# A change to a kernel

A Trainium2 kernel in raw Bass. Each change is traced through the code before it is run; then its result is given, and at the end why.

## The inputs

From the reference program:

~~~python
kernel_name = 'mk_gnn_ffn_d1_gnn_r32_2652e0'
~~~

The reference program's inputs, by name, type and shape:

~~~text
x: float32 [50000, 256]
src: int32 [50000]
dst: int32 [50000]
L0_gnn_W1: float32 [256, 256]
L0_gnn_b1: float32 [256]
L0_gnn_W2: float32 [256, 256]
L0_gnn_b2: float32 [256]
L0_ffn_sW1: float32 [256, 256]
L0_ffn_sb1: float32 [256]
L0_ffn_sW2: float32 [256, 128]
L0_ffn_sb2: float32 [128]
L0_ffn_sW3: float32 [128, 256]
L0_ffn_sb3: float32 [256]
L0_ffn_eW1: float32 [4, 256, 128]
L0_ffn_eb1: float32 [4, 128]
L0_ffn_eW2: float32 [4, 128, 64]
L0_ffn_eb2: float32 [4, 64]
L0_ffn_eW3: float32 [4, 64, 256]
L0_ffn_eb3: float32 [4, 256]
L0_ffn_gW: float32 [256, 4]
L0_ffn_gb: float32 [4]
~~~

## The kernel

This version passes the check below. Parts that the changes do not touch are left out, as marked.

~~~python
from contextlib import ExitStack
import numpy as np
import concourse.bass as bass
from concourse import mybir
F32, F32R, F16, I32 = mybir.dt.float32, mybir.dt.float32r, mybir.dt.float16, mybir.dt.int32
ALU = mybir.AluOpType
ACT = mybir.ActivationFunctionType
AX = mybir.AxisListType
P = 128
N = 50000
E = 50000
D = 256
FT = D // P
GN = 500
NG = N // GN
SP_ = 125
NS = GN // SP_
EQ = 5
CAP = EQ * P
NT = NG * EQ
EP = 125
EC = E // EP
CB = 5
BK = 5
STR = BK * CB
# ... lines 26 to 31 stand in the diff
NEG_UP = 2 ** 15 - HALF_SRC
NX = 4
H1T = 6
H2T = 3
NB3 = 14
NF1 = 4
L1_BANKS = (0, 1, 4, 5, 0, 1)
# ... lines 39 to 45 stand in the diff
        def sb(name, shape, dt, c=ctx):
            return c.enter_context(nc.sbuf_tensor(name, shape, dt))
        bank = [ctx.enter_context(nc.psum_tensor(f"bank{b}", [P, 512], F32)) for b in range(8)]
        ident_sb = sb("ident_sb", [P, P], F32)
        iota_sb = sb("iota_sb", [P, GN], F32)
        bias12 = sb("bias12", [P, NS, D], F32)
        bl1_sb = sb("bl1_sb", [P, H1T], F32)
        bl2_sb = sb("bl2_sb", [P, H2T], F32)
        gb_sb = sb("gb_sb", [P, NX], F32)
        tie_sb = sb("tie_sb", [P, NX, NX], F32)
        half_neg = sb("half_neg", [P, EQ], F32)
        ones_r = sb("ones_r", [P, 8], F32R)
        zeros_r = sb("zeros_r", [P, 8], F32R)
        w1_hl = sb("w1_hl", [P, 2, FT, D], F32R)
        w2_hl = sb("w2_hl", [P, 2, FT, D], F32R)
        wl1_hl = sb("wl1_hl", [P, 2, FT, H1T * P], F32R)
        wl2_hl = sb("wl2_hl", [P, 2, 6, P], F32R)
        wl3_hl = sb("wl3_hl", [P, 2, H2T, D], F32R)
        gw_hl = sb("gw_hl", [P, 2, FT, 8], F32R)
        b3_r = sb("b3_r", [NB3, D], F32R)
        selg_r = sb("selg_r", [NB3, 2, P], F32R)
        src_of_slot = sb("src_of_slot", [P, NT], I32)
        col_of_slot = sb("col_of_slot", [P, NT], F32)
        rounds_sb = sb("rounds_sb", [1, 1], I32)
        s_passed = sem("lone_waits_passed")
        def wait_alone(eng, on, value):
            eng.wait_ge(on, value)
            if not isinstance(value, int):
                eng.sem_inc(s_passed, 1)
        s_w = sem("weights_loaded")
        s_cst = sem("constants_loaded")
        s_edge_in = sem("edges_loaded")
        s_bs = sem("bias_ready")
        with ExitStack() as c0:
            stage = {}
            parts = (("w1", w1t, w1_hl, 1), ("w2", w2t, w2_hl, 1), ("wl1", wl1, wl1_hl, 1),
                     ("wl2", wl2, wl2_hl, 1), ("wl3", wl3, wl3_hl, 1))
            for nm, ap, hl, _ in parts:
                stage[nm] = sb("st_" + nm, [P, *hl.shape[2:]], F32, c0)
            st_gw = sb("st_gw", [P, FT, NX], F32, c0)
            st_b3 = sb("st_b3", [NB3, D], F32, c0)
            st_b3b = sb("st_b3b", [NB3, D], F32, c0)
            st_sel = sb("st_sel", [NB3, 3, P], F32, c0)
            st_b = sb("st_b", [P, 2, D], F32, c0)
            b3_hi = sb("b3_hi", [NB3, D], F32R, c0)
            b3_lo = sb("b3_lo", [NB3, D], F32, c0)
            s_hi = sem("weight_high_ready")
            s_lo = sem("weight_low_ready")
            with nc.Block() as block:
                @block.sync
                def _(sp):
                    for nm, ap, _, _ in parts:
                        sp.dma_start(stage[nm][:], ap).then_inc(s_w, 16)
                    sp.dma_start(st_gw[:], gw).then_inc(s_w, 16)
                    sp.dma_start(st_b3[:], b3).then_inc(s_w, 16)
                    sp.dma_start(st_sel[:], selg).then_inc(s_w, 16)
                    sp.dma_start(st_b[:], b12.partition_broadcast(P)).then_inc(s_w, 16)
                    sp.dma_start(ident_sb[:], ident).then_inc(s_cst, 16)
                    sp.dma_start(iota_sb[:], iota).then_inc(s_cst, 16)
                    sp.dma_start(bl1_sb[:], bl1).then_inc(s_cst, 16)
                    sp.dma_start(bl2_sb[:], bl2).then_inc(s_cst, 16)
                    sp.dma_start(gb_sb[:], gb.partition_broadcast(P)).then_inc(s_cst, 16)
                    sp.dma_start(tie_sb[:], tie).then_inc(s_cst, 16)
                @block.vector
                def _(dve):
                    dve.wait_ge(s_w, 16 * 9)
                    n = 0
                    for nm, _, hl, _ in parts:
                        dve.tensor_copy(hl[:, 0], stage[nm][:]).then_inc(s_hi, 1)
                        n += 1
                        dve.wait_ge(s_hi, n)
                        dve.tensor_tensor(hl[:, 1], stage[nm][:], hl[:, 0].bitcast(F32),
                                          ALU.subtract).then_inc(s_lo, 1)
                    dve.tensor_copy(gw_hl[:, 0, :, 0:NX], st_gw[:]).then_inc(s_hi, 1)
                    dve.tensor_copy(gw_hl[:, 1, :, 0:NX], st_gw[:]).then_inc(s_hi, 1)
                    dve.memset(gw_hl[:, 1, :, NX:8].bitcast(F32), 0.0).then_inc(s_lo, 1)
                    dve.wait_ge(s_hi, n + 2)
                    dve.tensor_tensor(gw_hl[:, 0, :, NX:8], st_gw[:],
                                      gw_hl[:, 0, :, 0:NX].bitcast(F32),
                                      ALU.subtract).then_inc(s_lo, 1)
                    dve.tensor_copy(b3_hi[:], st_b3[:]).then_inc(s_hi, 1)
                    dve.wait_ge(s_hi, n + 3)
                    dve.tensor_tensor(b3_lo[:], st_b3[:], b3_hi[:].bitcast(F32),
                                      ALU.subtract).then_inc(s_hi, 1)
                    dve.wait_ge(s_hi, n + 4)
                    dve.tensor_scalar(st_b3b[:], b3_lo[:], st_sel[:, 2, 1:2], None,
                                      ALU.mult).then_inc(s_hi, 1)
                    dve.wait_ge(s_hi, n + 5)
                    dve.scalar_tensor_tensor(out=b3_r[:], in0=b3_hi[:].bitcast(F32),
                                             scalar=st_sel[:, 2, 0:1], in1=st_b3b[:],
                                             op0=ALU.mult, op1=ALU.add).then_inc(s_lo, 1)
                    dve.tensor_copy(selg_r[:], st_sel[:, 0:2]).then_inc(s_lo, 1)
                    for s in range(NS):
                        dve.tensor_tensor(bias12[:, s], st_b[:, 0], st_b[:, 1],
                                          ALU.add).then_inc(s_bs, 1)
                    dve.memset(half_neg[:], -0.5).then_inc(s_bs, 1)
# ... lines 142 to 151 stand in the diff
            t0 = sb("t0", [EP, EC], F32, c1)
            t1 = sb("t1", [EP, EC], F32, c1)
            t2 = sb("t2", [EP, EC], F32, c1)
            grp = sb("grp", [EP, EC], F32, c1)
            grp16 = sb("grp16", [EP, EC], F16, c1)
            src_pat = sb("src_pat", [EP, EC], I32, c1)
            src_val = sb("src_val", [EP, EC], F32, c1)
            col16 = sb("col16", [EP, EC], F16, c1)
            rank = sb("rank", [EP, EC], F32, c1)
            slot16 = sb("slot16", [EP, EC], F16, c1)
            tcol = sb("tcol", [EP, EC], F32, c1)
            tmax = sb("tmax", [1, 4], F32, c1)
# ... lines 164 to 180 stand in the diff
            s_rank = sem("ranks_ready")
            def dve_steps(dve):
                count = [0]
                def step(ins):
                    ins.then_inc(s_c, 1)
                    count[0] += 1
                    dve.wait_ge(s_c, count[0])
                return step
            with nc.Block() as block:
                @block.sync
                def _(sp):
                    sp.dma_start(ei[:, 0], src).then_inc(s_edge_in, 16)
# ... lines 193 to 203 stand in the diff
                    step(dve.tensor_copy(ef[:], ei[:]))
# ... lines 205 to 211 stand in the diff
                            oh[:, a], grp16[:, a].unsqueeze(2).to_broadcast([EP, STR, NG]),
                            io16[0:EP, 0:NG].unsqueeze(1).to_broadcast([EP, STR, NG]),
                            ALU.is_equal).then_inc(s_oh, 1)
                    step(dve.scalar_tensor_tensor(out=t1[:], in0=grp[:], scalar=-float(GN),
                                                  in1=ef[:, 0], op0=ALU.mult, op1=ALU.add))
                    step(dve.tensor_scalar(t0[:], t1[:], 1.0 / NS, -0.375, ALU.mult, ALU.add))
                    step(dve.tensor_scalar(t2[:], t0[:], RND, RND, ALU.add, ALU.subtract))
                    step(dve.scalar_tensor_tensor(out=t0[:], in0=t2[:], scalar=-float(NS),
                                                  in1=t1[:], op0=ALU.mult, op1=ALU.add))
                    step(dve.tensor_scalar(t1[:], t0[:], float(SP_), 1.0, ALU.mult, ALU.add))
                    step(dve.tensor_tensor(col16[:], t1[:], t2[:], ALU.add))
                    step(dve.tensor_scalar(t0[:], ef[:, 1], HALF_SRC - 0.5, float(NEG_UP),
                                           ALU.is_gt, ALU.mult))
                    step(dve.tensor_tensor(t1[:], t0[:], ef[:, 1], ALU.add))
                    step(dve.tensor_scalar(t2[:], t1[:], float(F16_LO), None, ALU.add))
                    step(dve.tensor_copy(src_pat[:], t2[:]))
                    step(dve.tensor_copy(src_val[:], src_pat[:].bitcast(F16)[:, 0:2 * EC:2]))
                    dve.wait_ge(s_base, 1)
                    for s_ in range(STR):
# ... lines 231 to 246 stand in the diff
                            dve.wait_ge(s_prod, it * BK + (BK + b + 1))
# ... lines 248 to 254 stand in the diff
                                oh[:, bass.ds(it * STR + b * CB, CB)], ALU.mult)\
                               .then_inc(s_prod, 1)
                            if b:
# ... lines 258 to 264 stand in the diff
                                           ALU.subtract))
                    step(dve.tensor_copy(rounds_sb[:], tmax[:, 2:3]))
                @block.tensor
                def _(pe):
# ... lines 269 to 277 stand in the diff
                    with pe.Fori(0, NIT - 2) as it:
                        pe.wait_ge(s_oh, it + 2)
                        for b in range(BK):
                            totals(it + 1, b, False, False)
# ... lines 282 to 313 stand in the diff
            cols1 = sb("cols1", [EP, UNR, CB, NT], F16, c1)
            tpat = sb("tpat", [P, NT], I32, c1)
            tsrc = sb("tsrc", [P, NT], F32, c1)
            tneg = sb("tneg", [P, NT], F32, c1)
            rank_r = sb("rank_r", [EP, EC], F32, c1)
            class TableSems:
                def __init__(self, tag, ahead):
                    self.ahead = ahead
                    self.step = sem(tag + "table_step")
                    self.row1 = sem(tag + "slot_onehots_ready")
                    self.rowv = sem(tag + "slot_sources_ready")
                    self.rowc = sem(tag + "slot_columns_ready")
                    self.col = sem(tag + "table_onehots_ready")
                    self.added = sem(tag + "table_chunks_added")
                    self.sums = sem(tag + "table_sums_done")
                    self.out = sem(tag + "table_written")
            NB = NTI * UNR
            def table_vector(dve, T, r, rk):
                steps = [0]
                def step(ins):
                    ins.then_inc(T.step, 1)
                    steps[0] += 1
                    if steps[0] < 7:
                        dve.wait_ge(T.step, r * 7 + steps[0])
                    else:
                        wait_alone(dve, T.step, r * 7 + 7)
                step(dve.tensor_scalar(t0[:], rk[:], 1.0 / P, -0.498, ALU.mult, ALU.add))
                step(dve.tensor_scalar(t1[:], t0[:], RND, RND, ALU.add, ALU.subtract))
                step(dve.scalar_tensor_tensor(out=t0[:], in0=t1[:], scalar=-float(P),
                                              in1=rk[:], op0=ALU.mult, op1=ALU.add))
                step(dve.tensor_scalar(t2[:], t1[:], 0.0, None, ALU.is_lt))
                step(dve.scalar_tensor_tensor(out=tcol[:], in0=t1[:], scalar=EQ - 0.5, in1=t2[:],
                                              op0=ALU.is_gt, op1=ALU.add))
                step(dve.scalar_tensor_tensor(out=slot16[:], in0=tcol[:], scalar=1000.0,
                                              in1=t0[:], op0=ALU.mult, op1=ALU.add))
                step(dve.scalar_tensor_tensor(out=tcol[:], in0=grp[:], scalar=float(EQ),
                                              in1=t1[:], op0=ALU.mult, op1=ALU.add))
                with dve.Fori(0, NTI) as it:
                    for u in range(UNR):
                        at = it * (UNR * CB) + u * CB
                        dve.wait_ge(T.added, r * (NB + UNR) + it * UNR + (u + 1))
                        dve.tensor_tensor(
                            rows1[:, u],
                            slot16[:, bass.ds(at, CB)].unsqueeze(2).to_broadcast([EP, CB, P]),
                            io16[0:EP, 0:P].unsqueeze(1).to_broadcast([EP, CB, P]),
                            ALU.is_equal).then_inc(T.row1, 1)
                        for j in range(CB):
                            ins = dve.tensor_scalar(cols1[:, u, j], io16[0:EP, 0:NT],
                                                    tcol[:, bass.ds(at + j, 1)], None,
                                                    ALU.is_equal)
                        ins.then_inc(T.col, 1)
                def last(ins, k):
                    ins.then_inc(T.out, 1)
                    dve.wait_ge(T.out, r * 9 + (k + T.ahead))
                dve.wait_ge(T.sums, r + 1)
                dve.tensor_copy(col_of_slot[:], bank[1][:, 0:NT]).then_inc(T.out, 1)
                last(dve.memset(tpat[:], 0), 2)
                last(dve.tensor_copy(tpat[:].bitcast(F16)[:, 0:2 * NT:2], bank[0][:, 0:NT]), 3)
                last(dve.tensor_copy(tsrc[:], tpat[:]), 4)
                last(dve.tensor_scalar(tneg[:], tsrc[:], 2.0 ** 15 - 0.5, -float(NEG_UP),
                                       ALU.is_gt, ALU.mult), 5)
                last(dve.scalar_tensor_tensor(out=tsrc[:], in0=tsrc[:], scalar=1.0 - F16_LO,
                                              in1=tneg[:], op0=ALU.add, op1=ALU.add), 6)
                last(dve.tensor_scalar(tneg[:], col_of_slot[:], 0.5, None, ALU.is_gt), 7)
                last(dve.tensor_tensor(tsrc[:], tsrc[:], tneg[:], ALU.mult), 8)
                dve.tensor_scalar(src_of_slot[:], tsrc[:], -1.0, None, ALU.add).then_inc(T.out, 1)
            def table_pool(pool, T, r):
                with pool.Fori(0, NTI) as it:
                    for u in range(UNR):
                        at = it * (UNR * CB) + u * CB
                        pool.wait_ge(T.row1, r * NB + it * UNR + (u + 1))
                        pool.tensor_tensor(
                            rowsv[:, u, 1], rows1[:, u],
                            col16[:, bass.ds(at, CB)].unsqueeze(2)
                            .to_broadcast([EP, CB, P]), ALU.mult).then_inc(T.rowc, 1)
            def table_scalar(act, T, r):
                with act.Fori(0, NTI) as it:
                    for u in range(UNR):
                        act.wait_ge(T.row1, r * NB + it * UNR + (u + 1))
                        for j in range(CB):
                            ins = act.activation(
                                rowsv[:, u, 0, j], rows1[:, u, j], ACT.Copy,
                                scale=src_val[:, bass.ds(it * (UNR * CB) + (u * CB + j), 1)])
                        ins.then_inc(T.rowv, 1)
            def table_tensor(pe, T, r):
# ... lines 399 to 404 left out
                with pe.Fori(0, NTI) as it:
                    for u in range(UNR):
                        n = r * NB + it * UNR + (u + 1)
                        pe.wait_ge(T.col, n)
                        for v, ready in ((0, T.rowv), (1, T.rowc)):
                            pe.wait_ge(ready, n)
                            for j in range(CB):
# ... lines 412 to 418 left out
            with ExitStack() as cx:
# ... lines 420 to 432 left out
                R = {n: sem("more_" + n) for n in
                     "zeros cleared slots gathered stats rstd vector split sums out added".split()}
                with nc.Block() as block:
                    @block.sync
                    def _(sp):
                        rounds = sp.value_load(rounds_sb[0:1, 0:1], min_val=1, max_val=E // CAP + 1)
                        with sp.If(rounds > 1):
                            sp.wait_ge(R["zeros"], 2)
                            with sp.Fori(0, NG) as g:
                                sp.dma_start(agg_x[bass.ds(g, 1)][0],
                                             r_sum[:].rearrange("p f n -> p (f n)"))\
                                  .then_inc(R["cleared"], 16)
                                sp.dma_start(cnt_x[bass.ds(g, 1)][0], r_cnt[:])\
                                  .then_inc(R["cleared"], 16)
                            sp.wait_ge(R["cleared"], 32 * NG)
                    @block.gpsimd
                    def _(pool):
                        rounds = pool.value_load(rounds_sb[0:1, 0:1], min_val=1,
                                                 max_val=E // CAP + 1)
                        with pool.If(rounds > 1):
                            pool.wait_ge(R["cleared"], 32 * NG)
                            with pool.Fori(0, rounds - 1) as r:
                                table_pool(pool, TX, r)
                                wait_alone(pool, TX.out, r * 9 + 10)
                                with pool.Fori(0, NG) as g:
                                    n = r * NG + g
# ... lines 459 to 476 left out
                                    pool.dma_start(agg_x[bass.ds(g, 1)][0],
                                                   r_sum[:].rearrange("p f n -> p (f n)"),
                                                   accum_op=ALU.add).then_inc(R["added"], 16)
                                    pool.dma_start(cnt_x[bass.ds(g, 1)][0], r_cnt[:],
# ... lines 481 to 483 left out
                    def _(dve):
                        rounds = dve.value_load(rounds_sb[0:1, 0:1], min_val=1,
                                                max_val=E // CAP + 1)
                        with dve.If(rounds > 1):
                            dve.memset(r_sum[:], 0.0).then_inc(R["zeros"], 1)
                            dve.memset(r_cnt[:], 0.0).then_inc(R["zeros"], 1)
# ... lines 490 to 493 left out
                            with dve.Fori(0, rounds - 1) as r:
                                dve.tensor_scalar(rank_r[:], rank_r[:], -float(CAP), None,
                                                  ALU.add).then_inc(R["split"], 1)
                                dve.wait_ge(R["split"], r * (NG + 1) + 3)
                                table_vector(dve, TX, r, rank_r)
                                with dve.Fori(0, NG) as g:
                                    n = r * NG + g
                                    steps = [0]
                                    def step(ins, k=1):
                                        ins.then_inc(R["vector"], 1)
                                        steps[0] += 1
                                        if k:
                                            dve.wait_ge(R["vector"], n * VS + steps[0])
# ... lines 507 to 515 left out
                                    for q in range(EQ):
                                        step(dve.tensor_scalar(
                                            r_rows[:, q, :], r_rows[:, q, :], r_mv[:, q, 0:1],
                                            r_rstd[:, q:q + 1], ALU.subtract, ALU.mult))
# ... lines 520 to 538 left out
                    def _(pe):
                        rounds = pe.value_load(rounds_sb[0:1, 0:1], min_val=1,
                                               max_val=E // CAP + 1)
                        with pe.If(rounds > 1):
                            with pe.Fori(0, rounds - 1) as r:
                                table_tensor(pe, TX, r)
                                with pe.Fori(0, NG) as g:
                                    n = r * NG + g
# ... lines 547 to 580 left out
        with ExitStack() as c2:
# ... lines 582 to 634 left out
            s_more = sem("more_sums_loaded")
            s_agf = sem("all_sums_ready")
            x_v = x.rearrange("(g p s) d -> g p s d", p=SP_, s=NS)
            out_v = out.rearrange("(g p s) d -> g p s d", p=SP_, s=NS)
            s_x = [sem(f"x_loaded{h}") for h in range(2)]
            s_rows = [sem(f"rows_gathered{h}") for h in range(2)]
            s_store = [sem(f"out_stored{h}") for h in range(2)]
# ... lines 642 to 650 left out
            S = {n: sem(n) for n in names}
            class G:
# ... lines 653 to 657 left out
                def at(self):
# ... lines 659 to 679 left out
            def gather(pool, g):
# ... lines 681 to 683 left out
                pool.tensor_copy(slots[g.h][:], src_of_slot[:, bass.ds(g.at() * EQ, EQ)])\
# ... lines 685 to 699 left out
            def edges_vector_nb(dve, g):
                dve.wait_ge(S["e_rstd_ready"], g.n(1, 1))
                dve.scalar_tensor_tensor(out=e_nb[:], in0=e_mv[:, :, 0], scalar=-1.0,
                                         in1=e_rstd[:], op0=ALU.mult,
                                         op1=ALU.mult).then_inc(S["e_nb_ready"], 1)
            def edges_pool_oh(pool, g):
                if g.c:
                    pool.wait_ge(S["e_oh_ready"], g.n(EQ))
                pool.tensor_copy(cols[:], col_of_slot[:, bass.ds(g.at() * EQ, EQ)])\
# ... lines 709 to 725 left out
            def edges_scalar_hi(act, g):
# ... lines 727 to 729 left out
                act.copy(e_hi[:], rows[g.h][:]).then_inc(S["e_hi_ready"], 1)
# ... lines 731 to 753 left out
            def ln1_vector_nb(dve, g):
                dve.wait_ge(S["l1_rstd_ready"], g.n(1, 1))
                dve.scalar_tensor_tensor(out=ln[1]["nb"][:], in0=ln[1]["mv"][:, :, 0], scalar=-1.0,
                                         in1=ln[1]["rstd"][:], op0=ALU.mult,
                                         op1=ALU.mult).then_inc(S["l1_nb_ready"], 1)
# ... lines 759 to 771 left out
            def to_hi(act, dst, g, f, b, done, ready):
                act.wait_ge(S[done], g.n(2 if done != "agg_done" else 3, f + 1))
                act.copy(dst[:, f, :], bank[b][:, 0:GN]).then_inc(S[ready], 1)
# ... lines 775 to 905 left out
            def step_scalar(act, i, more, front, back, prep):
                g, p = i + 1, i + 2
                def ag_high(f):
                    if f == 0 and g.c:
                        act.wait_ge(S["gnn_done"], g.n(2))
                    if more:
                        act.wait_ge(s_agf, g.n(FT, f + 1))
                        act.copy(ag_hi[:, f, :], agf_sb[:, f, :]).then_inc(S["agg_hi_ready"], 1)
# ... lines 914 to 920 left out
                if front:
                    ag_high(1)
                    if not more:
                        act.wait_ge(S["agg_done"], g.n(3, 3))
                        act.copy(cnt_sb[:], bank[6][0:8, 0:GN]).then_inc(S["cnt_ready"], 1)
                if back:
                    act.wait_ge(S["lg_done"], i.n(1, 1))
                    act.copy(lgT_sb[:], bank[7][0:8, 0:GN]).then_inc(S["lgT_ready"], 1)
# ... lines 929 to 939 left out
                def h1_high(t):
# ... lines 941 to 943 left out
                    act.copy(h1_hi[:, t, :], h1f[t % NF1][:]).then_inc(S["h1_hi_ready"], 1)
                if back:
# ... lines 946 to 957 left out
                    act.copy(wT_r[:], bank[6][0:NB3, 0:GN]).then_inc(S["wT_ready"], 1)
                if prep:
                    edges_scalar_norm(act, p)
                if back:
# ... lines 962 to 967 left out
                    def h2_high(t):
# ... lines 969 to 974 left out
                        act.copy(h2_hi[:, t, :], h2f[t][:]).then_inc(S["h2_hi_ready"], 1)
# ... lines 976 to 984 left out
            def gates_vector(dve, i):
                own = [0]
                NGS = 13
                def step(ins):
                    ins.then_inc(S["gates_own"], 1)
                    own[0] += 1
                    dve.wait_ge(S["gates_own"], i.n(NGS, own[0]))
# ... lines 992 to 994 left out
                dve.tensor_reduce(z[:], lg, AX.X, ALU.add).then_inc(S["gate_step"], 1)
# ... lines 996 to 999 left out
                step(dve.tensor_reduce(g1[:], z[:], AX.X, ALU.max))
# ... lines 1001 to 1003 left out
                step(dve.tensor_reduce(g1[:], ga[:], AX.X, ALU.add))
                step(dve.reciprocal(g2[:], g1[:]))
                r = g2[:].unsqueeze(2).to_broadcast(b4)
                step(dve.tensor_tensor(ga[:], ga[:], r, ALU.mult))
# ... lines 1008 to 1013 left out
                step(dve.tensor_reduce(grank[:], gpair[:], AX.X, ALU.add))
                dve.wait_ge(S["exp_ready"], i.n(2, 2))
                step(dve.scalar_tensor_tensor(out=gd[:], in0=grank[:], scalar=1.5, in1=gy[:],
                                              op0=ALU.is_lt, op1=ALU.mult))
                step(dve.tensor_reduce(g1[:], gd[:], AX.X, ALU.add))
# ... lines 1019 to 1021 left out
                step(dve.tensor_tensor(gd[:], gd[:], r, ALU.mult))
# ... lines 1023 to 1028 left out
            def graph_vector(dve, g, j):
# ... lines 1030 to 1035 left out
                for s in (2 * j, 2 * j + 1):
                    dve.scalar_tensor_tensor(
# ... lines 1038 to 1040 left out
                        op0=ALU.mult, op1=ALU.add).then_inc(S["x1_ready"], 1)
# ... lines 1042 to 1047 left out
            def step_vector(dve, i, more, front, back, prep):
# ... lines 1049 to 1106 left out
                def gated(t):
                    dve.wait_ge(S["gate_bc_done"], i.n(2, t + 1))
                    dve.wait_ge(S["h2_relu_ready"], i.n(H2T, t + 1))
                    dve.tensor_tensor(h2f[t][:], h2f[t][:], bank[6 + t][:, 0:GN],
                                      ALU.mult).then_inc(S["h2_gated"], 1)
# ... lines 1112 to 1135 left out
                if front:
# ... lines 1137 to 1139 left out
                    for s in range(NS):
                        dve.tensor_scalar(x1n_sb[:, s, :], x1_sb[g.h][:, s, :],
                                          L["mv"][:, s, 0:1], L["rstd"][:, s:s + 1],
                                          ALU.subtract, ALU.mult).then_inc(S["x1n_ready"], 1)
# ... lines 1144 to 1152 left out
            def load_x(sp, g):
# ... lines 1154 to 1157 left out
                sp.dma_start(x_sb[g.h][:], x_v[bass.ds(g.at(), 1)][0] if not isinstance(g.k, int)
                             else x_v[g.at()]).then_inc(s_x[g.h], 16)
            def load_more(sp, g):
# ... lines 1161 to 1163 left out
                at = bass.ds(g.at(), 1)
                if isinstance(g.k, int):
                    at = slice(g.at(), g.at() + 1)
                sp.dma_start(more_sb[:].rearrange("p f n -> p (f n)"), agg_x[at][0])\
                  .then_inc(s_more, 16)
                sp.dma_start(more_cnt[:], cnt_x[at][0]).then_inc(s_more, 16)
            def step_sync(sp, i, more, back, load):
                if load:
                    load_x(sp, i + 3)
                if more and (not isinstance(i.k, int) or i.c + 2 < NG):
                    load_more(sp, i + 2)
                if back:
                    sp.wait_ge(S["out_ready"], i.n(2, 2))
                    sp.dma_start(out_v[bass.ds(i.at(), 1)][0] if not isinstance(i.k, int)
                                 else out_v[i.at()], out_sb[i.h][:]).then_inc(s_store[i.h], 16)
# ... lines 1179 to 1189 left out
            def steps(run, eng):
                run(eng, G(0, -1))
                run(eng, G(0, 0))
                run(eng, G(0, 1))
                run(eng, G(0, 2))
                with eng.Fori(0, (NG - 6) // 2) as k:
                    run(eng, G(k, 3))
                    run(eng, G(k, 4))
                for c in range(NG - 3, NG):
                    run(eng, G(0, c))
            def flags(i):
                if not isinstance(i.k, int):
                    return dict(front=True, back=True, prep=True, load=True)
                return dict(front=i.c + 1 < NG, back=i.c >= 0, prep=i.c + 2 < NG,
                            load=i.c + 3 < NG)
# ... lines 1205 to 1210 left out
            with nc.Block() as block:
                @block.sync
                def _(sp):
                    def program(more):
# ... lines 1215 to 1218 left out
                        def run(e, i):
                            f = flags(i)
                            step_sync(e, i, more, f["back"], f["load"])
                        steps(run, sp)
                        for h in range(2):
                            sp.wait_ge(s_store[h], 16 * (NG // 2))
                    either(sp, program)
                @block.gpsimd
                def _(pool):
                    pool.wait_ge(S["rows_cleared"], 2)
                    gather(pool, G(0, 0))
                    gather(pool, G(0, 1))
                    layernorm_pool(pool, G(0, 0), 0, e_mv, "e", EQ)
                    edges_pool_oh(pool, G(0, 0))
                    layernorm_pool(pool, G(0, 0), 1, ln[1]["mv"], "l1", NS)
                    xb_pool(pool, G(0, 0))
                    def run(e, i):
                        f = flags(i)
                        step_pool(e, i, f["front"], f["prep"], f["load"])
                    steps(run, pool)
                @block.vector
                def _(dve):
                    for h in range(2):
                        dve.memset(rows[h][:], 0.0).then_inc(S["rows_cleared"], 1)
                    dve.memset(wst[:], 1.0).then_inc(S["rows_cleared"], 1)
                    dve.wait_ge(S["rows_cleared"], 3)
                    def program(more):
                        p = G(0, 0)
                        edges_vector_a(dve, p)
                        ln1_vector_a(dve, p)
                        edges_vector_nb(dve, p)
                        ln1_vector_nb(dve, p)
                        edges_vector_lo(dve, p)
                        def run(e, i):
                            f = flags(i)
                            step_vector(e, i, more, f["front"], f["back"], f["prep"])
                        steps(run, dve)
                    either(dve, program)
                @block.scalar
                def _(act):
                    def program(more):
                        edges_scalar_norm(act, G(0, 0))
                        edges_scalar_hi(act, G(0, 0))
                        ln1_scalar(act, G(0, 0))
                        def run(e, i):
                            f = flags(i)
                            step_scalar(e, i, more, f["front"], f["back"], f["prep"])
                        steps(run, act)
                    either(act, program)
                @block.tensor
                def _(pe):
                    def run(e, i):
                        f = flags(i)
                        step_tensor(e, i, f["front"], f["back"])
                    steps(run, pe)
def _rows(a):
    return np.ascontiguousarray(a)
def kernel(**inputs):
    import concourse.bacc as bacc
    from concourse.bass_utils import run_bass_kernel_spmd
    v = {k: np.asarray(a) for k, a in inputs.items()}
    f = "L0_ffn_"
    def tiles(w):
        return _rows(w.reshape(w.shape[0] // P, P, w.shape[1]).transpose(1, 0, 2))
    e1 = v[f + "eW1"]
    l1 = np.concatenate([e1[e] for e in range(NX)] + [v[f + "sW1"]], axis=1)
    e2 = v[f + "eW2"]
    half = np.zeros_like(e2[0])
    l2 = np.stack([np.concatenate([e2[e], half] if e % 2 == 0 else [half, e2[e]], axis=1)
                   for e in range(NX)] + [v[f + "sW2"][0:P], v[f + "sW2"][P:2 * P]], axis=1)
    l3 = np.concatenate([v[f + "eW3"].reshape(NX * 64, D), v[f + "sW3"]], axis=0)
    b1 = np.concatenate([v[f + "eb1"].reshape(-1), v[f + "sb1"]]).reshape(H1T, P).T
    b2 = np.concatenate([v[f + "eb2"].reshape(-1), v[f + "sb2"]]).reshape(H2T, P).T
    b3 = np.concatenate([v[f + "eb3"]] * 3 + [v[f + "sb3"][None]] * 2, axis=0)
    selg = np.zeros((NB3, 3, P), np.float32)
    for e in range(NX):
        for k in range(2):
            selg[k * NX + e, e // 2, (e % 2) * 64:(e % 2) * 64 + 64] = 1
    low = np.array([0] * 8 + [1] * 4 + [0, 1])
    selg[:, 2, 0] = 1 - low
    selg[:, 2, 1] = low
# ... lines 1300 to 1305 stand in the diff
        "b12": np.stack([v["L0_gnn_b1"], v["L0_gnn_b2"]]),
# ... lines 1307 to 1313 stand in the diff
    }
    nc = bacc.Bacc("TRN2", target_bir_lowering=False, num_devices=1)
    arrays, args = {}, {}
    for name, a in named.items():
        a = _rows(a)
        arrays["in_" + name] = a
        args[name] = nc.dram_tensor("in_" + name, a.shape, mybir.dt.from_np(a.dtype),
                                    kind="ExternalInput").ap()
    out = nc.dram_tensor("out", (N, D), F32, kind="ExternalOutput").ap()
    agg_x = nc.dram_tensor("agg_x", (NG, P, FT * GN), F32, kind="Internal").ap()
    cnt_x = nc.dram_tensor("cnt_x", (NG, 8, GN), F32, kind="Internal").ap()
    build(nc, out=out, agg_x=agg_x, cnt_x=cnt_x, **args)
    return run_bass_kernel_spmd(nc, [arrays], core_ids=[0]).results[0]["out"]
~~~

## The check

Each version is built for the chip and then run in the instruction-level simulator with its race detector on. The run must end, and the outputs must be finite and agree with the reference within bounds. A version can fail by a data race, a semaphore race, a deadlock, NaN or inf, wrong values, a read of memory that it has not written, or a refusal by the build. The simulator fills memory that was never written with NaN and refuses most reads of bytes that still belong to an earlier tile. The race detector takes semaphore waits and drains, with what follows from them, as order. Queue order serves between TensorE's matmuls and transposes, except in the row-tile case below; on another engine it does not order a compute instruction's write after an earlier compute instruction's read, whatever the distance. It also counts as data races, when nothing orders them, two engines on one PSUM bank and 32-partition quadrant, reads included; two matmuls from different row tiles of one tiling mode into one bank and quadrant; and two Pool instructions in which different Q7 cores both read or both write the same 16 partitions, the cores being counted from each operand's start partition. A wait on an engine's compute instruction covers its earlier compute instructions. Most reads of SBUF or PSUM bytes last written under another tensor's name are refused, padding included.

## Change 1, to the kernel above

~~~diff
--- before.py
+++ after.py
@@ -26,6 +26,7 @@
 NIT = EC // STR
 UNR = 4
 NTI = EC // (UNR * CB)
+LR = 96
 LOW = 32
 F16_LO = 1024
 HALF_SRC = 25000
@@ -39,7 +40,7 @@
 EPS = 1e-5
 RND = 12582912.0
 def build(nc, x, src, dst, w1t, w2t, b12, wl1, bl1, wl2, bl2, wl3, b3, gw, gb,
-          ident, upper16, iota16, iota, selg, tie, out, agg_x, cnt_x):
+          ident, bases16, upper16, iota16, iota, selg, tie, out, agg_x, cnt_x):
     with ExitStack() as ctx:
         def sem(name):
             return ctx.enter_context(nc.semaphore(name))
@@ -142,10 +143,10 @@
                     dve.memset(ones_r[:].bitcast(F32), 1.0).then_inc(s_bs, 1)
                     dve.memset(zeros_r[:].bitcast(F32), 0.0).then_inc(s_bs, 1)
         with ExitStack() as c1:
-            up16 = sb("up16", [EP, EP], F16, c1)
+            up16 = sb("up16", [EP, EP + 1], F16, c1)
+            base16 = sb("base16", [EP + 1, EP + 1], F16, c1)
             io16 = sb("io16", [P, GN], F16, c1)
-            ones16 = sb("ones16", [EP, EP], F16, c1)
-            units_row = sb("units_row", [1, EP], F16, c1)
+            ones16 = sb("ones16", [EP, EP + 1], F16, c1)
             zero16 = sb("zero16", [EP, GN], F16, c1)
             ei = sb("ei", [EP, 2, EC], I32, c1)
             ef = sb("ef", [EP, 2, EC], F32, c1)
@@ -164,17 +165,16 @@
             c_oh = ExitStack()
             oh = sb("oh", [EP, EC, NG], F16, c_oh)
             prod = sb("prod", [EP, BK, CB, NG], F32, c_oh)
-            base = sb("base", [1, STR + 1, NG], F32, c_oh)
-            base_t = sb("base_t", [1, STR, NG], F32, c_oh)
-            base_hi = sb("base_hi", [1, STR, NG], F16, c_oh)
-            run16 = sb("run16", [1, STR, NG], F16, c_oh)
+            base = sb("base", [EP + 1, STR + 1, NG], F32, c_oh)
+            base_t = sb("base_t", [EP + 1, STR, NG], F32, c_oh)
+            base_hi = sb("base_hi", [EP + 1, STR, NG], F16, c_oh)
+            run16 = sb("run16", [EP + 1, STR, NG], F16, c_oh)
             s_c = sem("sort_step")
             s_c0 = sem("sort_constants_loaded")
             s_oh = sem("group_onehots_ready")
             s_one = sem("ones_ready")
             s_tot = sem("stream_totals_ready")
             s_base = sem("stream_bases_ready")
-            s_next = sem("next_prefix_in_psum")
             s_run = sem("running_prefix_ready")
             s_pre = sem("prefix_in_psum")
             s_prod = sem("prefix_selected")
@@ -193,11 +193,11 @@
                     sp.dma_start(ei[:, 1], dst).then_inc(s_edge_in, 16)
                     sp.dma_start(io16[:], iota16).then_inc(s_c0, 16)
                     sp.dma_start(up16[:], upper16).then_inc(s_c0, 16)
+                    sp.dma_start(base16[:], bases16).then_inc(s_c0, 16)
                 @block.vector
                 def _(dve):
                     step = dve_steps(dve)
                     dve.memset(ones16[:], 1.0).then_inc(s_one, 1)
-                    dve.memset(units_row[:], float(LOW)).then_inc(s_one, 1)
                     dve.memset(zero16[:], 0.0).then_inc(s_one, 1)
                     dve.memset(base[:, 0], 0.0).then_inc(s_base, 1)
                     dve.wait_ge(s_edge_in, 32)
@@ -205,7 +205,7 @@
                     step(dve.tensor_scalar(t0[:], ef[:, 0], 1.0 / GN, -0.499, ALU.mult, ALU.add))
                     step(dve.tensor_scalar(grp[:], t0[:], RND, RND, ALU.add, ALU.subtract))
                     step(dve.tensor_copy(grp16[:], grp[:]))
-                    dve.wait_ge(s_c0, 32)
+                    dve.wait_ge(s_c0, 48)
                     for k in range(NIT):
                         a = slice(k * STR, (k + 1) * STR)
                         dve.tensor_tensor(
@@ -231,16 +231,17 @@
                         dve.wait_ge(s_tot, s_ // CB + 1)
                         dve.tensor_tensor(
                             base[:, s_ + 1], base[:, s_],
-                            bank[s_ // CB][0:1, (s_ % CB) * NG:(s_ % CB + 1) * NG],
+                            bank[s_ // CB][0:EP + 1, (s_ % CB) * NG:(s_ % CB + 1) * NG],
                             ALU.add).then_inc(s_base, 1)
                         dve.wait_ge(s_base, s_ + 2)
                     step(dve.tensor_scalar(base_t[:], base[:, 0:STR], 1.0 / LOW, -0.49,
                                            ALU.mult, ALU.add))
                     step(dve.tensor_scalar(base_hi[:], base_t[:], RND, RND, ALU.add,
                                            ALU.subtract))
-                    dve.scalar_tensor_tensor(out=run16[:], in0=base_hi[:], scalar=-float(LOW),
-                                             in1=base[:, 0:STR], op0=ALU.mult,
-                                             op1=ALU.add).then_inc(s_run, BK)
+                    dve.tensor_copy(run16[0:LR], base_hi[0:LR]).then_inc(s_base, 1)
+                    dve.scalar_tensor_tensor(out=run16[LR:EP + 1], in0=base_hi[LR:EP + 1],
+                                             scalar=-float(LOW), in1=base[LR:EP + 1, 0:STR],
+                                             op0=ALU.mult, op1=ALU.add).then_inc(s_run, BK)
                     dve.nop().then_inc(s_prod, BK)
                     with dve.Fori(0, NIT) as it:
                         def selected(b):
@@ -248,7 +249,7 @@
                             dve.tensor_reduce(rank[:, bass.ds(it * STR + b * CB, CB)], prod[:, b],
                                               AX.X, ALU.add).then_inc(s_rank, 1)
                         for b in range(BK):
-                            dve.wait_ge(s_pre, it * BK + (b + 1))
+                            dve.wait_ge(s_run, it * BK + (BK + b + 1))
                             dve.tensor_tensor(
                                 prod[:, b],
                                 bank[b][0:EP, 0:CB * NG].rearrange("p (c g) -> p c g", c=CB),
@@ -258,7 +259,7 @@
                                 selected(b - 1)
                         selected(BK - 1)
                     dve.wait_ge(s_rank, NIT * BK)
-                    step(dve.tensor_reduce(tmax[:, 0:1], base[:, STR], AX.X, ALU.max))
+                    step(dve.tensor_reduce(tmax[:, 0:1], base[0:1, STR], AX.X, ALU.max))
                     step(dve.tensor_scalar(tmax[:, 1:2], tmax[:, 0:1], 1.0 / CAP, 0.4995,
                                            ALU.mult, ALU.add))
                     step(dve.tensor_scalar(tmax[:, 2:3], tmax[:, 1:2], RND, RND, ALU.add,
@@ -269,9 +270,9 @@
                     def onehots(at):
                         return oh[:, bass.ds(at, CB)].rearrange("p c g -> p (c g)")
                     def totals(k, b, first, last):
-                        return pe.matmul(bank[b][0:1, 0:CB * NG], ones16[:, 0:1],
+                        return pe.matmul(bank[b][0:EP + 1, 0:CB * NG], ones16[:],
                                          onehots(k * STR + b * CB), start=first, stop=last)
-                    pe.wait_ge(s_one, 3)
+                    pe.wait_ge(s_one, 2)
                     pe.wait_ge(s_oh, 1)
                     for b in range(BK):
                         totals(0, b, True, False)
@@ -282,32 +283,27 @@
                     pe.wait_ge(s_oh, NIT)
                     for b in range(BK):
                         totals(NIT - 1, b, False, True).then_inc(s_tot, 1)
-                    pe.wait_ge(s_c0, 32)
+                    pe.wait_ge(s_c0, 48)
+                    pe.wait_ge(s_base, STR + 2)
                     with pe.Fori(0, NIT) as it:
                         for b in range(BK):
                             n = it * BK + b
                             at = it * STR + b * CB
                             run = run16[:, b * CB:(b + 1) * CB].rearrange("p c g -> p (c g)")
-                            high = base_hi[:, b * CB:(b + 1) * CB].rearrange("p c g -> p (c g)")
-                            o = bank[b][0:EP, 0:CB * NG]
+                            o = bank[b][0:EP + 1, 0:CB * NG]
                             pe.wait_ge(s_prod, n + 1)
                             pe.wait_ge(s_run, n + 1)
-                            pe.matmul(o, ones16[0:1, :], run, start=True, stop=False)
-                            pe.matmul(o, units_row[:], high, start=False, stop=False)
+                            pe.matmul(o, base16[:], run, start=True, stop=False)
                             pe.matmul(o, up16[:], onehots(at), start=False,
                                       stop=True).then_inc(s_pre, 1)
-                            o = bank[BK + b % 3][0:EP, 0:CB * NG]
-                            pe.wait_ge(s_run, n + (BK - 1))
-                            pe.matmul(o, ones16[0:1, :], run, start=True, stop=False)
-                            pe.matmul(o, ones16[:], onehots(at), start=False,
-                                      stop=True).then_inc(s_next, 1)
                 @block.scalar
                 def _(act):
                     with act.Fori(0, NIT) as it:
                         for b in range(BK):
-                            act.wait_ge(s_next, it * BK + (b + 1))
-                            act.copy(run16[:, b * CB:(b + 1) * CB].rearrange("p c g -> p (c g)"),
-                                     bank[BK + b % 3][0:1, 0:CB * NG]).then_inc(s_run, 1)
+                            act.wait_ge(s_pre, it * BK + (b + 1))
+                            act.copy(run16[LR:EP + 1, b * CB:(b + 1) * CB]
+                                     .rearrange("p c g -> p (c g)"),
+                                     bank[b][LR:EP + 1, 0:CB * NG]).then_inc(s_run, 1)
             c_oh.close()
             rows1 = sb("slot_oh", [EP, UNR, CB, P], F16, c1)
             rowsv = sb("slot_val", [EP, UNR, 2, CB, P], F16, c1)
@@ -1300,6 +1296,9 @@
     tie = np.zeros((P, NX, NX), np.float32)
     for e in range(NX):
         tie[:, e, :e] = -1.1754944e-38
+    bases16 = np.zeros((EP + 1, EP + 1), np.float16)
+    bases16[0, :EP] = LOW
+    bases16[EP, :] = 1
     named = {
         "x": v["x"], "src": v["src"].reshape(EP, EC), "dst": v["dst"].reshape(EP, EC),
         "w1t": tiles(v["L0_gnn_W1"].T), "w2t": tiles(v["L0_gnn_W2"].T),
@@ -1307,7 +1306,8 @@
         "wl1": tiles(l1), "bl1": b1, "wl2": l2, "bl2": b2, "wl3": tiles(l3), "b3": b3,
         "gw": tiles(v[f + "gW"]), "gb": v[f + "gb"],
         "ident": np.eye(P, dtype=np.float32),
-        "upper16": np.triu(np.ones((EP, EP)), 1).astype(np.float16),
+        "bases16": bases16,
+        "upper16": np.triu(np.ones((EP, EP + 1)), 1).astype(np.float16),
         "iota16": np.tile(np.arange(GN), (P, 1)).astype(np.float16),
         "iota": np.tile(np.arange(1, GN + 1), (P, 1)).astype(np.float32),
         "selg": selg, "tie": tie,
~~~

### Trace

1. Hunks in order.
- `LR = 96`; `build` gains `bases16`.
- `up16`, `ones16` become [125, 126]; new `base16` [126, 126] F16; `units_row` goes.
- `base`, `base_t`, `base_hi`, `run16` grow from 1 to 126 partitions; `s_next` goes.
- Third DMA on `s_c0`; waits 32 → 48 on DVE and PE.
- `units_row` memset goes; `s_one` wait 3 → 2.
- Base sums read `bank[..][0:126]`.
- `run16[0:96]` gets `base_hi` (increments `s_base`); `run16[96:126]` gets the low part (`s_run` += 5).
- The DVE product waits on `s_run` instead of `s_pre`.
- `tmax` reads `base[0:1, STR]`.
- `totals` writes 126 partitions.
- PE adds `wait_ge(s_base, STR + 2)`, one matmul with `base16`, no banks 5 to 7.
- ACT waits on `s_pre`, copies `bank[b][96:126]` to `run16[96:126]`.
- Host: `bases16`, wider `upper16`.

2. Constants: EC = 400, STR = 25, NIT = 16, NG = 100, CB·NG = 500 columns, inside one 512-column bank.

3. Space. A tile on one partition already reserves its bytes on all partitions, so the four grown tiles cost nothing more. `base16` adds 252 bytes, `units_row` frees 250, `up16` and `ones16` add 2 each. Growth is negligible.

4. Load counts. `io16`, `up16`, `base16` give 48 on `s_c0`, and both waiters ask for the full 48. `ones16` and `zero16` give `s_one` = 2, which the PE waits for. Shapes: `np.triu(np.ones((EP, EP + 1)), 1)` is [125, 126] and `bases16` is [126, 126], matching their tiles.

5. Totals. `ones16[:]` is K = 125, M = 126; the one-hots have 125 partitions; the output is `bank[b][0:126, 0:500]`. The `start=True` matmul at k = 0 covers four quadrants of bank b, one group per bank. All 126 rows hold the same column totals. `dve.memset(base[:, 0], 0.0)` now covers 126 partitions, so `base[:, s_ + 1]` reads written bytes on every row. One input is in PSUM, one in SBUF, both from partition 0.

6. Is `s_base` = 27 met by one increment only? Memset gives 1; the 25 adds give 26, each followed by `wait_ge(s_base, s_ + 2)`, the last at 26. The `tensor_copy(run16[0:LR], ...)` gives 27 = STR + 2. All come from DVE. It reads `base_hi` after the `step` wait on that write. The PE wait at 27 also puts the DVE's reads of the totals before the first `start=True` overwrite of those banks.

7. The low part. Operands `run16[96:126]`, `base_hi[96:126]`, `base[96:126, 0:25]` span 30 partitions, all starting at partition 96, a quadrant start. The Trainium skill, VectorE: DVE Perf Modes, says the compiler refuses a `scalar_tensor_tensor` whose SBUF inputs start at different partitions; here both start at 96 and the scalar is an immediate. The neighbour before it writes partitions 0 to 95 of `run16`, disjoint bytes, and both only read `base_hi`. Together they write all 126 rows under the name `run16`, so the K = 126 read meets no NaN that a zero weight would spread.

8. Values. `matmul(o, base16, run)` gives out[m] = 32·run[0] + run[125] for m < 125, and out[125] = run[125], since `bases16[0, :EP] = LOW` stops before column 125 and `bases16[EP, :] = 1`. Row 0 of `run16` is `base_hi` and ACT never overwrites it, as ACT writes only from 96. The second matmul adds Σ over p < m of the one-hots; column 125 of `upper16` is 1 for all p = 0..124, so row 125 receives run[125] plus the full column total. That equals the removed matmul pair `ones16[0:1]·run + ones16·onehots`. The rank rows equal the old low + 32·high + prefix.

9. Do rows 96 to 124 spoil the sum? ACT copies whole prefixes (32·hi + low + partial) into F16 rows 96 to 124. Their weights in `base16` are zero, so only finiteness matters. A prefix is at most E = 50000, below the F16 maximum of 65504; rounding is harmless at weight zero. Row 125 holds the low part plus one stream's counts, at most 31 + 16·125 = 2031, exact in F16 and the same range as before.

10. Running `s_run` by hand. It starts at 5; ACT's copy n (n = 5·it + b) raises it to n + 6.
- PE trip n waits `s_run` ≥ n + 1. n = 0..4: met by the initial 5. n = 5: needs 6, copy 0, which wrote slot b = 0 and read bank 0. n = 79: needs 80, copy 74, slot 4.
- ACT n waits `s_pre` ≥ n + 1, posted by the second matmul of trip n. The Trainium skill, PSUM — Partial Sum Buffer, states that matmuls start and complete in program order, so the first matmul's read of `run16` slot b is over before ACT overwrites it.
- DVE n waits `s_run` ≥ it·5 + 5 + b + 1 = n + 6: n = 0 needs 6, n = 42 needs 48, n = 79 needs 85 = 5 + 80, the final value. Each is exactly copy n.

11. Do DVE and ACT meet in one bank and quadrant? Both now read bank b, quadrant 3 (DVE 0:125, ACT 96:126), and reads against reads count. The wait of step 10 puts product n after copy n. In the other direction, copy n + 5 follows matmul n + 5, which follows `wait_ge(s_prod, n + 6)`, product n (`s_prod` starts at 5). The chain PE n → ACT n → DVE n → PE n + 5 serialises the bank, and it also carries the dropped `s_pre` wait for DVE.

12. Do the two producers of `s_run` race? ACT's first increment follows `s_pre` ≥ 1, which follows PE's `s_run` ≥ 1, met only by DVE's +5. So the +5 lands first, and every later value has one source.

13. Deadlock. DVE n needs ACT n, which needs PE n, which needs product n − 5 and copy n − 5. `selected(b - 1)` waits on the DVE's own earlier product. Every such chain leads back to a smaller n, with n < 5 fed by the initial increments. The write of `prod[:, b]` after the earlier reduce involves lines 258 onward only as printed unchanged; PE still gates it through the same `s_prod` count.

14. Removed block. With it go `wait_ge(s_run, n + (BK - 1))`, `s_next` and ACT's wait on it; they guarded banks 5 to 7, now unused here. ACT's write to `run16[96:126]` after DVE's initial write is ordered by the chain of step 12. `base[0:1, STR]` matches the one partition of `tmax` and was written before the wait at 26. No use of `units_row` or `s_next` remains in the printed lines.

15. Weighing. Counts agree, every read row has a writer, values reproduce the old sums, and no cycle forms. The riskiest new access is the pair of ACT and DVE reads of quadrant 3 of `bank[b]`, closed by `dve.wait_ge(s_run, it * BK + (BK + b + 1))` and, for the next round, by `pe.wait_ge(s_prod, n + 1)`. The version is expected to pass.

Verdict before the run: it passes the check (chance of passing: 88 in 100).

### Result

The version passed the check.

## Why change 1 passed

A near version failed with a data race:

~~~text
PsumBankConflict: PSUM bank conflict (core 0): DVE READ(bank0) and the earlier Activation READ(bank0) both use PSUM bank 0, partitions 96-127, and nothing orders them: the earlier instruction is Activation instruction #1 and engine DVE is only synchronized with Activation instructions through #0.
Prior Instruction I-545 : ACT TensorCopy wait:S[prefix_in_psum]>=R[Activation_tmp_542] out=[dt.float16@run16_set+240000:[[2500, 30], [1, 500]]] in=[dt.float32@bank0_set+49152:[[512, 30], [1, 500]]]  update:S[running_prefix_ready]++1
[cut]
~~~

From that version to this one:

~~~diff
--- before.py
+++ after.py
@@ -250,5 +250,5 @@
                                               AX.X, ALU.add).then_inc(s_rank, 1)
                         for b in range(BK):
-                            dve.wait_ge(s_pre, it * BK + (b + 1))
+                            dve.wait_ge(s_run, it * BK + (BK + b + 1))
                             dve.tensor_tensor(
                                 prod[:, b],
~~~

The change moves the running count into row 125 of `bank[b]`, so ACT now copies `bank[b][LR:EP + 1, 0:CB * NG]` (partitions 96 to 125) while DVE reads `bank[b][0:EP, 0:CB * NG]` (partitions 0 to 124). Both touch the quadrant 96-127 of one bank. Before the change ACT read `bank[BK + b % 3]`, so DVE's wait on `s_pre` was enough.

The rule is in the check and in the Trainium skill, PSUM — Partial Sum Buffer: two engines on one bank and quadrant collide, reads against reads included. Message and skill page agree.

The line that holds is `dve.wait_ge(s_run, it * BK + (BK + b + 1))`. `s_run` starts at 5 and copy n raises it to n + 6, the value waited for, so product n follows copy n. The next copy from that bank follows through `pe.wait_ge(s_prod, n + 1)` and `s_pre`.

The near version kept `dve.wait_ge(s_pre, it * BK + (b + 1))`, the same value ACT waits for, so nothing orders the two reads. The message names that pair: I-545, ACT waiting on `prefix_in_psum` and reading 30 partitions of bank 0, against a DVE read "only synchronized with Activation instructions through #0". The pass is a simulator result; the chip was not run.

The trace in hindsight. The forecast was right, by the right cause: steps 10 and 11 named the pair in the near version's message and the wait that orders it. One reason, in step 13, is false by the printed code, though the run does not depend on it.

Step 13 said that PE gates the write of `prod[:, b]` after the earlier reduce through `s_prod`; PE's wait covers product n, not the reduce that follows it. What orders the write is the wait in `selected`: reduce n precedes product n + 2 on DVE, and `selected` waits for product n + 2 before product n + 5 is issued. The change leaves that wait as it was. Step 7's legality of 30 partitions from 96 rested on the quadrant start and the equal-start rule; the result settles that the build accepts it. The result also settles, for these inputs in the simulator, step 9's finite rows 96 to 124 and step 8's sums.

To carry over. When a change moves one engine's PSUM read into a bank that another engine also reads, compare their 32-partition quadrants, since two reads collide too. If both wait on the same producer, check that one also waits on the other's completion, and that the next round is ordered in the other direction.
